# A change to a kernel

A Trainium2 kernel in raw Bass. Each change is traced through the code before it is run; then its result is given, and at the end why.

## The inputs

From the reference program:

~~~python
kernel_name = 'mk_perceiver_d2_seqx_r4_8c0ce6'
~~~

The reference program's inputs, by name, type and shape:

~~~text
x: float32 [2, 256, 256]
ctx_1024: float32 [2, 4096, 256]
mask_1x1xSxS2_ik1: int32 [1, 1, 256, 4096]
L0_xattn_wq: float32 [256, 256]
L0_xattn_wk: float32 [256, 256]
L0_xattn_wv: float32 [256, 256]
L0_xattn_wo: float32 [256, 256]
L0_xattn_rel_bias: float32 [32, 16]
L0_attn_W_in: float32 [256, 1024]
L0_attn_conv_w: float32 [512, 1, 4]
L0_attn_conv_b: float32 [512]
L0_attn_W_x: float32 [512, 33]
L0_attn_A_log: float32 [512, 16]
L0_attn_D_param: float32 [512]
L0_attn_W_out: float32 [512, 256]
L0_ffn_W_r: float32 [256, 256]
L0_ffn_W_k: float32 [256, 256]
L0_ffn_W_v: float32 [256, 256]
L0_ffn_mu_r: float32 [256]
L0_ffn_mu_k: float32 [256]
L1_xattn_Wq: float32 [256, 256]
L1_xattn_bq: float32 [256]
L1_xattn_Wk: float32 [256, 256]
L1_xattn_bk: float32 [256]
L1_xattn_Wv: float32 [256, 256]
L1_xattn_bv: float32 [256]
L1_xattn_Wo: float32 [256, 256]
L1_xattn_bo: float32 [256]
L1_attn_time_decay: float32 [256]
L1_attn_time_first: float32 [256]
L1_attn_key_w: float32 [256, 256]
L1_attn_value_w: float32 [256, 256]
L1_attn_recep_w: float32 [256, 256]
L1_attn_out_w: float32 [256, 256]
L1_ffn_w_gate: float32 [1024, 256]
L1_ffn_w_up: float32 [1024, 256]
L1_ffn_w_down: float32 [256, 1024]
~~~

## The kernel

This version passes the check below. Parts that the changes do not touch are left out, as marked.

~~~python
from contextlib import ExitStack
import numpy as np
import concourse.bass as bass
from concourse import mybir
F32 = mybir.dt.float32
BF16 = mybir.dt.bfloat16
I32 = mybir.dt.int32
ALU = mybir.AluOpType
ACT = mybir.ActivationFunctionType
AX = mybir.AxisListType
B, T, D = 2, 256, 256
S = 4096
H, DH = 16, 16
R = B * T
RT = R // 128
KC = D // 128
CH = 512
NCH = B * S // CH
HG = 4
NG = H // HG
NT = S // 128
QT = NT // 4
VW = DH + 1
ROWS = 6 * DH
KROWS = ROWS + 3
DI = 512
DC = DI // 128
NS = 16
NB = 32
TW = 384
RW = 640
VEC = 640
FI = 1024
FC = FI // 128
MASKED = -1e20
MASKED_BF16 = -(173 / 128) * 2.0 ** 66
PIECES = 16
SUMMED = PIECES + 13
KEEP = SUMMED + 1
KEPT = KEEP + 4
SHOWN = KEPT + 4
LOWEST = -3.0e38
ROUND = 12582912.0
EPS = 1e-5
UNITS = 2 * HG * (S // CH)
STEPS = 2 * NG
UNITS_AT = (((1, 1, 1),) + ((1, 2, 2), (1, 1, 2)) * 6 + ((1, 0, 1), (1, 1, 2), (0, 0, 1)),
            ((1, 2, 1), (1, 2, 1), (1, 2, 1), (1, 2, 2)) * 3 + ((1, 2, 1), (0, 0, 1), (1, 1, 2), (1, 1, 2)))
OWN = 13
ROWS_AT = 14
def total(L, j0, j1):
    return sum(map(sum, UNITS_AT[L][j0:j1]))
LEAD = [total(L, OWN, NT // 2) for L in range(2)]
DONE = [total(L, OWN, ROWS_AT) for L in range(2)]
def units_at(L, k, j, part):
    first = total(L, OWN if j >= OWN else 0, j) + sum(UNITS_AT[L][j][:part])
    first, k = (first, k + 2) if j >= OWN else (first + LEAD[L], k + 1)
    return [(k, first + m) for m in range(UNITS_AT[L][j][part] if k < STEPS else 0)]
def rows_before(L, k):
    return min(UNITS * (k + 1) + DONE[L], UNITS * STEPS)
def bank_turn(L, n):
    return n + max(0, n - DONE[L]) // UNITS
def masked_by_act(k, i):
    return i % 2 == 1 and i % 8 != 1
def masked_upto(k, i):
    return sum(masked_by_act(kk, ii) for kk in range(k + 1) for ii in range(i + 1 if kk == k else NT))
def unit(u):
    q, r = divmod(u, UNITS // 4)
    hh, r = divmod(r, 4)
    tt, c2 = divmod(r, 2)
    return q, hh, tt, 2 * q + c2
def build(nc, A, out):
    ctx = ExitStack()
    with ctx:
        def sb(name, shape, dt):
            return ctx.enter_context(nc.sbuf_tensor(name, shape, dt))
        sems = {}
        def sem(name):
            if name not in sems:
                sems[name] = ctx.enter_context(nc.semaphore(name))
            return sems[name]
        k_dram = [nc.dram_tensor(f"k_parts{L}", (H, 3 * DH, B * S), BF16, kind="Internal").ap() for L in range(2)]
        v_dram = [nc.dram_tensor(f"v_ones{L}", (NG, 128, B * NT * HG * VW), F32, kind="Internal").ap() for L in range(2)]
        q_dram = [nc.dram_tensor(f"q_parts{L}", (3, H * DH, R), BF16, kind="Internal").ap() for L in range(2)]
        keep_dram = nc.dram_tensor("keep_rows", (4, 128), F32, kind="Internal").ap()
        bias_dram = nc.dram_tensor("bias_vectors", (H, 128 + 2 * VEC), F32, kind="Internal").ap()
        x = sb("x", [128, RT, D], F32)
        xn = sb("xn", [128, RT, D], F32)
        xnT = sb("xnT", [128, KC, R], F32)
        wo_pad = sb("wo_pad", [128, NG, D], F32)
        identf = sb("identf", [128, 128], F32)
        identb = sb("identb", [128, 128], BF16)
        lessb = sb("lessb", [128, 128], BF16)
        zsel = sb("zsel", [128, HG], F32)
        onesf = sb("onesf", [128, 128], F32)
        bcself = sb("bcself", [96, 32], F32)
        bcsel = sb("bcsel", [96, 32], BF16)
        stats = sb("stats", [128, RT, 6], F32)
        mv = sb("mv", [128, RT, 2], F32)
        vare = sb("vare", [128, RT], F32)
        nhalf = sb("nhalf", [128, RT], F32)
        rstd = sb("rstd", [128, RT], F32)
        mx = sb("mx", [128, 8, 8], F32)
        mneg = sb("mneg", [128, 8], F32)
        mres = sb("mres", [128, 8], F32)
        mparts = sb("mparts", [128, 3, 8], BF16)
        zr = sb("zr", [128, 64], F32)
        cols = sb("cols", [128, 64], F32)
        fsc = sb("fsc", [128, 48], F32)
        acoef = sb("acoef", [128, DC * NS], F32)
        Kz = [sb(f"Kz{b}", [128, HG, S], BF16) for b in range(B)]
        Tz = sb("Tz", [128, H * 3 * CH], BF16)
        Vz = sb("Vz", [128, B, NT * HG * VW], F32)
        Qz = sb("Qz", [128, H * R], BF16)
        Pz = sb("Pz", [128, 8960], F32)
        OT = sb("OT", [128, NG, R], F32)
        PS = ctx.enter_context(nc.psum_tensor("PS", [128, 8, 512], F32))
        K0, K1 = (Kz[b][:, :, :].rearrange("p h s -> p (h s)").bitcast(F32) for b in range(B))
        Vf = Vz[:, :, :].rearrange("p a b -> p (a b)")
        Qf = Qz[:, :].bitcast(F32)
        OTf = OT[:, :, :].rearrange("p g r -> p (g r)")
        junk = Pz[:, 8192:8960].bitcast(BF16).rearrange("p (a n) -> p a n", a=3)
        def probs(i):
            return Pz[:, 1024 * (i % 4):1024 * (i % 4) + 1024]
        def tile3(zone, o, c, n):
            return zone[:, o:o + c * n].rearrange("p (c n) -> p c n", c=c)
        Tf = Tz[:, 0:4 * S].bitcast(F32)
        ctxf = [tile3(Tf, 1024 * n, KC, CH) for n in range(4)]
        def ctxb(L, i, s):
            return Pz[:, 1024 * s:1024 * s + 1024].rearrange("p (k s) -> p k s", k=KC) if L else ctxf[(2 * i + s) % 4]
        def ctx_sem(L, i, s):
            return (sem(f"kv_ctx{s}"), 16 * (i + NCH // 4 + 1)) if L else (sem(f"kv_ctx{(2 * i + s) % 4}"), 16 * ((2 * i + s) // 4 + 1))
        def kb(s, half, part):
            o = 2048 + 1536 * s + 256 * (3 * half + part)
            return Pz[:, o:o + 256].bitcast(BF16)
        def kres(half):
            return Pz[:, 5120 + 512 * half:5632 + 512 * half]
        def vb(s):
            return Pz[:, 6144 + 1088 * s:6144 + 1088 * s + 1088].rearrange("p (g w) -> p g w", g=NG)
        wk = [tile3(Tf, 4096, KC, D), tile3(K0, 0, KC, D)]
        wv = [tile3(Tf, 4608, KC, D), tile3(K0, 512, KC, D)]
        wq = [tile3(Tf, 5120, KC, D), tile3(Pz, 1536, KC, D)]
        win = tile3(K0, 1536, KC, 2 * DI)
        wx = tile3(K0, 3584, DC, 2 * NS + 1)
        wout = tile3(K0, 3716, DC, D)
        wr = tile3(Pz, 0, KC, D)
        wkey = tile3(Pz, 512, KC, D)
        wval = tile3(Pz, 1024, KC, D)
        relb = Pz[0:NB, 0:H]
        onehot = Pz[0:NB, 64:64 + 2 * VEC]
        bvec = OTf[0:H, 128:128 + 2 * VEC]
        bpad = Tf[0:H, 5632:5632 + 128 + 2 * VEC]
        bias_rows = Tz[:, 4 * S:4 * S + 2 * HG * RW].bitcast(F32).rearrange("p (h n) -> p h n", n=RW)
        bias_cols = Tz[:, 4 * S + 2 * HG * RW:4 * S + 2 * HG * (RW + TW)].bitcast(F32).rearrange("p (h n) -> p h n", n=TW)
        bjunk = Pz[:, 8320:8320 + CH].bitcast(BF16).rearrange("p (a n) -> p a n", a=2)
        qf = [tile3(K1, 0, 2, R), tile3(Pz, 2048, 2, R)]
        qr = [tile3(K1, 1024, 2, R), tile3(Pz, 3072, 2, R)]
        qpart = [[tile3(z, o + 512 * a, 2, R // 2).bitcast(BF16) for a in range(3)] for z, o in ((K1, 2048), (Qf, 2560))]
        bo_row = Pz[:, 8640:8896]
        maskall = Tz[:, 0:4 * S]
        masks = Tz[:, 0:2 * S].rearrange("p (t s) -> p t s", t=2)
        maskTs = Tz[:, 2 * S:4 * S].rearrange("p (i t) -> p i t", i=NT)
        pairs = maskTs.rearrange("p (i two) t -> p i two t", two=2)
        qsel = Tz[:, 22528:22528 + 3 * HG * ROWS].rearrange("p (n r) -> p n r", r=ROWS)
        keepcol = cols[:, 52:54]
        keepcolq = cols[:, 54:56]
        keeprow = Pz[:, 6144:6144 + T]
        keepq = Pz[:, 8192:8192 + T]
        rowsum = Pz[:, 4096:8192].rearrange("p (t s) -> p t s", t=2)
        shown = Pz[:, 4096:8192].bitcast(I32).rearrange("p (i t) -> p i t", t=T)
        gateq = Tz[:, 4 * S:4 * S + KC * FI].rearrange("p (k n) -> p k n", k=KC)
        upq = Tz[:, 4 * S + KC * FI:4 * S + 2 * KC * FI].rearrange("p (k n) -> p k n", k=KC)
        downq = Tz[:, 4 * S + 2 * KC * FI:4 * S + 2 * KC * FI + FC * D].rearrange("p (k n) -> p k n", k=FC)
        maski = [Pz[:, 4096 + 1024 * s:5120 + 1024 * s].bitcast(I32) for s in range(2)]
        XW = T + 3
        xin = K1[:, 0:DC * B * XW].rearrange("p (m b t) -> p m b t", m=DC, b=B)
        xc = tile3(K1, 2072, DC, R)
        uu = tile3(K1, 4120, DC, R)
        dt = K1[:, 6168:6680]
        abar = [PS[:, 2 + m_ % 2, :] for m_ in range(DC)]
        dbx = [tile3(Vf, 2048, DC, R), tile3(K1, 2072, DC, R)]
        res = tile3(Qf, 0, DC, R)
        Bc = [Qf[:, 2048:2560], Qf[:, 2560:3072]]
        tmp = Qf[:, 3072:3584]
        tmp2 = Qf[:, 3584:4096]
        hc = tile3(OTf, 0, DC, R)
        bcp = Tz[0:96, 24064:24576]
        bt32 = Pz[0:32, 8320:8576].bitcast(BF16)
        yg = tile3(K1, 0, DC, R)
        ysum = [PS[:, m_, :] for m_ in range(2)] + \
            [Tz[:, 4 * S + 1024 * m_:4 * S + 1024 * m_ + 1024].bitcast(F32) for m_ in range(2)]
        xr = tile3(Vf, 0, KC, R)
        xk = tile3(Vf, 1024, KC, R)
        rg = tile3(Vf, 2048, RT, D)
        ka = tile3(Qf, 0, KC, R)
        kq = tile3(Qf, 1024, KC, R)
        gated = tile3(Qf, 2048, RT, D)
        CB, CD, CW = 0, 4, 8
        CMR, CMK, CNR, CNK = 24, 26, 28, 30
        CBQ, CBK, CBV = 32, 34, 36
        CTD, CTF, CDP = 40, 42, 44
        def col(c):
            return cols[:, c:c + 1]
        block = ctx.enter_context(nc.Block())
        chain = [0]
        def mark(i_):
            chain[0] += 1
            i_.then_inc(sem("dve_chain"), 1)
        def settle(e):
            e.wait_ge(sem("dve_chain"), chain[0])
        def link(e, i_):
            mark(i_)
            settle(e)
        def kv_load(e, L, i, s):
            e.dma_start(ctxb(L, i, s), A["ctxT"][bass.ds(2 * i + s, 1)].rearrange("o p k s -> (o p) k s"))\
                .then_inc(ctx_sem(L, i, s)[0], 16)
        def kv_load_ahead(e, L, i, s):
            e.wait_ge(sem("kv_vps"), 2 * (2 * i + s + NCH * L + 1))
            kv_load(e, L, i + 1, s)
        def kv_store(e, L, i, s):
            c = 2 * i + s
            for half in range(2):
                e.wait_ge(sem(f"kv_lo{half}"), c + NCH * L + 2)
                for part in range(3):
                    dst = k_dram[L].rearrange("h (a d) s -> h a d s", a=3)[8 * half:8 * half + 8, part, :, bass.ds(c * CH, CH)]
                    e.dma_start(dst, kb(s, half, part)).then_inc(sem(f"kv_kstored{s}"), 16)
            e.wait_ge(sem("kv_vcopied"), 4 * (c + NCH * L) + 6)
            w = 4 * HG * VW
            g0 = 1 - L
            e.dma_start(v_dram[L].rearrange("g p w -> p g w")[:, g0:NG, bass.ds(c * w, w)], vb(s)[:, g0:NG, :])\
                .then_inc(sem(f"kv_vstored{s}"), 16)
        def kv_pe(e, L, i, s, between=None):
            c = 2 * i + s + NCH * L
            e.wait_ge(*ctx_sem(L, i, s))
            for half in range(2):
                e.wait_ge(sem(f"kv_lo{half}" if L else f"kv_res{half}"), c + 1)
                for k in range(KC):
                    m = e.matmul(PS[:, 4 + half, :], wk[L][:, k, half * 128:half * 128 + 128], ctxb(L, i, s)[:, k, :],
                                 start=(k == 0), stop=(k == KC - 1))
                m.then_inc(sem(f"kv_kps{half}"), 1)
                if between:
                    between(2 * half)
                e.wait_ge(sem("kv_vcopied"), 4 * c + 2 * half + 2)
                for st in range(2):
                    t = 2 * half + st
                    for k in range(KC):
                        m = e.matmul(PS[:, 6, st * D:st * D + D], ctxb(L, i, s)[:, k, t * 128:t * 128 + 128], wv[L][:, k, :],
                                     start=(k == 0), stop=(k == KC - 1))
                m.then_inc(sem("kv_vps"), 1)
                if between:
                    between(2 * half + 1)
        def kv_value_tile(s, half, st):
            t = 2 * half + st
            to = vb(s).rearrange("p g (t h w) -> p g t h w", t=4, w=VW)[:, :, t, :, 0:DH]
            return to, PS[:, 6, st * D:st * D + D].rearrange("p (g h d) -> p g h d", g=NG, d=DH)
        def kv_own_values(c, half, st):
            b, t = divmod(4 * c + 2 * half + st, NT)
            return Vz[:, b, t * HG * VW:(t + 1) * HG * VW].rearrange("p (h w) -> p h w", w=VW)[:, :, 0:DH]
        def kv_act_hi(e, L, i, s, half):
            c = 2 * i + s + NCH * L
            if half == 0:
                e.wait_ge(sem(f"kv_kstored{s}"), 96 * (i + NCH // 2 * L + 1))
            e.wait_ge(sem(f"kv_kps{half}"), c + 1)
            e.activation(kb(s, half, 0), PS[:, 4 + half, :], ACT.Identity,
                         bias=col(CBK + half) if L else 0.0).then_inc(sem(f"kv_hi{half}"), 1)
# ... lines 266 to 280 left out
        def kv_act_mid(e, i, s, half):
            c = 2 * i + s
            e.wait_ge(sem(f"kv_res{half}"), c + 2)
            e.activation(kb(s, half, 1), kres(half), ACT.Identity).then_inc(sem(f"kv_mid{half}"), 1)
        def kv_pe_less(e, i, s, half, part):
            e.wait_ge(sem(f"kv_{('hi', 'mid')[part]}{half}"), 2 * i + s + NCH + 1)
            e.matmul(PS[:, 4 + half, :], lessb[:, :], kb(s, half, part), start=False, stop=(part == 1),
                     skip_group_check=True).then_inc(sem(f"kv_res{half}"), 1)
        def kv_act_rest(e, i, s, half, part):
            e.wait_ge(sem(f"kv_res{half}"), 2 * (2 * i + s) + NCH + 1 + part)
            e.activation(kb(s, half, part), PS[:, 4 + half, :], ACT.Identity, bias=col(CBK + half))\
                .then_inc(sem(f"kv_{('hi', 'mid', 'lo')[part]}{half}"), 1)
# ... lines 293 to 303 left out
        def kv_dve(e, i, s, between=None):
            c = 2 * i + s
            for half in range(2):
                if between and half == 0:
                    between(0)
                e.wait_ge(sem(f"kv_hi{half}"), c + 1)
# ... lines 310 to 316 left out
        def kv_pool(e, i, s):
            c = 2 * i + s
            for half in range(2):
                e.wait_ge(sem(f"kv_mid{half}"), c + 1)
                e.tensor_tensor(kb(s, half, 2), kres(half), kb(s, half, 1), ALU.subtract)\
                    .then_inc(sem(f"kv_lo{half}"), 1)
        def kv_begin(e, L):
            for s in range(2):
                v = vb(s).rearrange("p g (t w) -> p g t w", w=VW)
                for g in range(NG):
                    e.memset(v[:, g, :, DH:VW], 1.0).then_inc(sem("kv_ones"), 1)
            if L == 0:
                e.memset(Vf.rearrange("p (t w) -> p t w", w=VW)[:, :, DH:VW], 1.0).then_inc(sem("kv_ones"), 1)
            e.wait_ge(sem("kv_ones"), 2 * NG * (L + 1) + 1)
        def kv_credits(e):
            for half in range(2):
                e.sem_inc(sem(f"kv_res{half}"), 1)
                e.sem_inc(sem(f"kv_lo{half}"), 1)
            e.sem_inc(sem("kv_vcopied"), 2)
            for s in range(2):
                e.sem_inc(sem(f"kv_kstored{s}"), 96)
                e.sem_inc(sem(f"kv_vstored{s}"), 16)
# ... lines 339 to 357 left out
        def ln_pool(e, k):
            for h in range(2):
                e.wait_ge(sem("ln_var"), 2 * k + h + 1)
                e.tensor_tensor(rstd[:, 2 * h:2 * h + 2], vare[:, 2 * h:2 * h + 2], nhalf[:, 2 * h:2 * h + 2], ALU.pow)\
                    .then_inc(sem("ln_rstd"), 1)
        def keep_busy(e, n, bank=6):
            for _ in range(n):
                e.matmul(PS[:, bank, :].rearrange("p (a n) -> p a n", n=128), identb[:, :],
                         identb[:, :].unsqueeze(1).broadcast_to([128, 4, 128]), start=True, stop=True,
                         skip_group_check=True)
        def ln_pe(e, k):
            for r in range(RT):
                e.wait_ge(sem("ln_norm"), RT * k + r + 1)
                for c in range(KC):
                    m = e.transpose(PS[:, c, r * 128:r * 128 + 128], xn[:, r, c * 128:c * 128 + 128], identf[:, :])
                    if r == RT - 1:
                        m.then_inc(sem("ln_tps"), 1)
            if k:
                keep_busy(e, 5)
        def ln_act(e, k):
            e.wait_ge(sem("ln_tps"), 2 * k + 1)
            e.activation(xnT[:, 0, :], PS[:, 0, :], ACT.Identity).then_inc(sem("ln_T"), 1)
        def q_pe(e, L, k):
            e.wait_ge(sem("ln_T"), 2 * (k + 1))
            e.wait_ge(sem(f"ld_wq{L}"), 16)
            for half in range(2):
                for c in range(KC):
                    m = e.matmul(PS[:, 2 + half, :], wq[L][:, c, half * 128:half * 128 + 128], xnT[:, c, :],
                                 start=(c == 0), stop=(c == KC - 1))
                m.then_inc(sem("q_ps"), 1)
        def q_dve_first(e):
            for half in range(2):
                e.wait_ge(sem("q_ps"), half + 1)
                mark(e.tensor_copy(qf[0][:, half, :], PS[:, 2 + half, :]))
            settle(e)
            e.tensor_copy(qpart[0][0], qf[0]).then_inc(sem("q_part"), 1)
            e.wait_ge(sem("q_part"), 1)
            link(e, e.tensor_tensor(qr[0], qf[0], qpart[0][0], ALU.subtract))
            e.tensor_copy(qpart[0][1], qr[0]).then_inc(sem("q_part"), 1)
            e.wait_ge(sem("q_part"), 2)
            e.tensor_tensor(qpart[0][2], qr[0], qpart[0][1], ALU.subtract).then_inc(sem("q_part"), 1)
        def q_dve_scaled(e, half):
            e.wait_ge(sem("q_ps"), 2 + half + 1)
            mark(e.scalar_tensor_tensor(out=qf[1][:, half, :].rearrange("p (b t) -> p b t", b=B),
                                        in0=PS[:, 2 + half, :].rearrange("p (b t) -> p b t", b=B),
                                        scalar=col(CBQ + half), in1=keepq.unsqueeze(1).broadcast_to([128, B, T]),
                                        op0=ALU.add, op1=ALU.mult))
        def q_dve_parts(e, half):
            f, r = qf[1][:, half, :], qr[1][:, half, :]
            p = [qpart[1][a][:, half, :] for a in range(3)]
            n = 3 + 3 * half
            settle(e)
            e.tensor_copy(p[0], f).then_inc(sem("q_part"), 1)
            e.wait_ge(sem("q_part"), n + 1)
            link(e, e.tensor_tensor(r, f, p[0], ALU.subtract))
            e.tensor_copy(p[1], r).then_inc(sem("q_part"), 1)
            e.wait_ge(sem("q_part"), n + 2)
            e.tensor_tensor(p[2], r, p[1], ALU.subtract).then_inc(sem("q_part"), 1)
        QBANK = (0, 1, 2, 0)
        def q_pool_tables(e):
            e.memset(qsel, 0.0).then_inc(sem("c_pool"), 1)
            e.wait_ge(sem("c_pool"), 4)
            own = identb[:, 0:HG * DH].rearrange("p (h d) -> p h d", d=DH).unsqueeze(2)
            for part, (r0, n) in enumerate(((0, 3), (3, 2), (5, 1))):
                to = qsel.rearrange("p (h a) (r d) -> p h a r d", a=3, d=DH)[:, :, part, r0:r0 + n, :]
                e.tensor_copy(to, own.broadcast_to([128, HG, n, DH])).then_inc(sem("c_pool"), 1)
        def q_pe_place(e, hh):
            if hh == 0:
                e.wait_ge(sem("c_pool"), 7)
            if hh == 3:
                e.wait_ge(sem("q_loaded0"), 6 * 16 + 24)
            for part in range(3):
                e.wait_ge(sem("q_part"), 3 + part + 1)
                m = e.matmul(PS[0:ROWS, QBANK[hh], :], qsel[:, 3 * hh + part, :], qpart[1][part][:, 0, :],
                             start=(part == 0), stop=(part == 2))
            m.then_inc(sem("q_ps"), 1)
        def q_act_place(e):
            for hh in range(HG):
                e.wait_ge(sem("q_ps"), 4 + hh + 1)
                e.activation(Qz[0:ROWS, hh * R:hh * R + R], PS[0:ROWS, QBANK[hh], :], ACT.Identity)\
                    .then_inc(sem("q_loaded0"), 24)
        def q_store_first(e):
            for part in range(3):
                e.wait_ge(sem("q_part"), part + 1)
                e.dma_start(q_dram[0][part].rearrange("(h p) r -> p h r", h=2), qpart[0][part])\
                    .then_inc(sem("q_stored"), 16)
        def q_store_half(e, half):
            for part in range(3):
                e.wait_ge(sem("q_part"), 3 + 3 * half + part + 1)
                e.dma_start(q_dram[1][part].rearrange("(h p) r -> h p r", h=2)[half], qpart[1][part][:, half, :])\
                    .then_inc(sem("q_stored"), 16)
        def q_load(e, L, g):
            e.wait_ge(sem("q_stored"), 3 * 16 * (2 + g // 2 if L else 1))
            for rows, part in enumerate([0, 0, 0, 1, 1, 2]):
                to = Qz[DH * rows:DH * rows + DH, HG * R * g:HG * R * g + HG * R].rearrange("p (h r) -> p h r", h=HG)
                of = q_dram[L][part, HG * DH * g:HG * DH * g + HG * DH, :].rearrange("(h d) r -> d h r", d=DH)
                e.dma_start(to, of).then_inc(sem(f"q_loaded{g}"), 16)
        UBANK = (4, 5, 7)
        def at_group(g, scale, more=0):
            return g[0] * scale + (g[1] * scale + more)
        def at_step(L, g, b, scale, more=0):
            return at_group(g, 2 * scale, (2 * NG * L + b) * scale + more)
        def at_load_keys(e, L, g, b, q):
            w = S // 4
            for rows in (3 * DH, 2 * DH, DH):
                r0 = {3: 0, 2: 3, 1: 5}[rows // DH] * DH
                src = k_dram[L][bass.ds(at_group(g, HG), HG), 0:rows, b * S + q * w:b * S + q * w + w]
                e.dma_start(Kz[b][r0:r0 + rows, :, q * w:q * w + w], src.rearrange("h r s -> r h s"))\
                    .then_inc(sem(f"at_k{b}{q}"), 16)
        def at_load_values(e, L, g, b, q):
            w = QT * HG * VW
            o = b * NT * HG * VW + q * w
            src = v_dram[L][bass.ds(at_group(g, 1), 1), :, o:o + w].rearrange("g p w -> (g p) w")
            e.dma_start(Vz[:, b, q * w:q * w + w], src).then_inc(sem(f"at_v{b}{q}"), 16)
        def at_load(e, L, g, b, also=None):
            for q in range(4):
                e.wait_ge(sem("at_pv"), at_step(L, g, b, NT, QT * (q + 1) + 4 - 2 * NT))
                at_load_keys(e, L, g, b, q)
                at_load_values(e, L, g, b, q)
                if also:
                    also(q)
        def unit_bank(L, k, u):
            return UBANK[bank_turn(L, UNITS * k + u) % 3]
        def rows_bank(L, k):
            return UBANK[(rows_before(L, k) + k) % 3]
        def at_count(L, k, scale, more=0):
            return (STEPS * L + k) * scale + more
        def at_pe_unit(e, L, k, u, bank=None):
            g, b = divmod(k, 2)
            q, hh, tt, c = unit(u)
            if u % (UNITS // 4) == 0:
                e.wait_ge(sem(f"at_k{b}{q}"), 48 * (NG * L + g + 1))
            if L == 1 and k == 0:
                if u < UNITS // 4 and u % 4 == 0:
                    e.wait_ge(sem("q_loaded0"), 6 * 16 + 24 * (u // 4 + 1))
            elif b == 0 and u == 0:
                e.wait_ge(sem(f"q_loaded{g}"), 6 * 16 * (L + 1))
            n = UNITS * k + u
            since = (n - DONE[L]) % UNITS if n >= UNITS + DONE[L] else UNITS
            if since == 2:
                e.wait_ge(sem("at_qrows"), at_count(L, k - 1, 2, 2))
            else:
                e.wait_ge(sem("at_seen"), at_count(L, k, UNITS, u + 1 + (since < 2)))
            o = (HG * g + hh) * R + b * T + tt * 128
            e.matmul(PS[:, unit_bank(L, k, u) if bank is None else bank, :], Qz[0:ROWS, o:o + 128],
                     Kz[b][0:ROWS, hh, c * CH:c * CH + CH], start=True, stop=True).then_inc(sem("at_unit"), 1)
        def at_pe_rows(e, L, k):
            e.wait_ge(sem("at_mparts"), at_count(L, k, 1, 1))
            e.wait_ge(sem("at_seen"), at_count(L, 0, UNITS, rows_before(L, k) + 1))
            for hh in range(HG):
                p0 = 96 - 32 * (hh // 2)
                for tt in range(2):
                    o = (hh % 2) * T + tt * 128
                    m = e.matmul(PS[p0:p0 + 3, rows_bank(L, k), o:o + 128], mparts[:, :, 2 * hh + tt], identb[:, :],
                                 start=True, stop=True)
            m.then_inc(sem("at_rows"), 1)
        def at_pe_scores(e, L, k, i):
            g, b = divmod(k, 2)
            if i == 0:
                e.wait_ge(sem("at_qrows"), at_count(L, k, 2, 2))
            e.wait_ge(sem("at_exp"), at_count(L, k, NT, i + 1))
            for hh in range(HG):
                bank = 2 * (i % 2) + hh // 2
                o = (hh % 2) * T
                if L == 1 and hh % 2 == 0 and i % 2 and not masked_by_act(k, i):
                    e.matmul(PS[:, bank, :].rearrange("p (h t) -> p h t", h=2), identb[:, :],
                             maskTs[:, i:i + 1, :].broadcast_to([128, 2, T]), start=True, stop=False,
                             skip_group_check=True)
                elif hh == 0 and L == 1 and i % 2:
                    e.wait_ge(sem("at_masked"), masked_upto(k, i))
                q = (HG * g + hh) * R + b * T
                m = e.matmul(PS[:, bank, o:o + T], Kz[b][0:KROWS, hh, i * 128:i * 128 + 128], Qz[0:KROWS, q:q + T],
                             start=(L == 0 or i % 2 == 0), stop=True, skip_group_check=True)
            m.then_inc(sem("at_scores"), 1)
        def at_pe_values(e, L, k, i):
            g, b = divmod(k, 2)
            if i == 0:
                e.wait_ge(sem("at_ocopied"), at_count(L, k, 1, 2))
            if i % QT == 0:
                if L == g == 0:
                    e.wait_ge(sem("kv_vcopied"), 4 * NCH + 2)
                else:
                    e.wait_ge(sem(f"at_v{b}{i // QT}"), 16 * (NG * L + g))
            if L == 1 and i % 2 == 0:
                e.wait_ge(sem("at_capped"), at_count(0, k, NT // 2, i // 2 + 1))
            else:
                e.wait_ge(sem("at_exp"), at_count(L, k, NT, i + 3))
            for hh in range(HG):
                o = (i * HG + hh) * VW
                m = e.matmul(PS[32 * hh:32 * hh + VW, 6, 0:T], Vz[:, b, o:o + VW],
                             probs(i)[:, hh * T:hh * T + T], start=(i == 0), stop=(i == NT - 1),
                             skip_group_check=True)
            m.then_inc(sem("at_pv"), 1)
        def at_pe_units(e, L, k, j, part):
            for kk, u in units_at(L, k, j, part):
                at_pe_unit(e, L, kk, u)
        def at_pe_step(e, L, k):
            for j in range(NT // 2):
                if j == ROWS_AT and k + 1 < STEPS:
                    at_pe_rows(e, L, k + 1)
                for part in range(2):
                    at_pe_units(e, L, k, j, part)
                    if j < NT // 2 - 1:
                        at_pe_scores(e, L, k, 2 * j + 2 + part)
                    elif k + 1 < STEPS:
                        at_pe_scores(e, L, k + 1, part)
                if k == STEPS - 1:
                    fin_pe_early(e, L, j)
                for part in range(2):
                    at_pe_values(e, L, k, 2 * j + part)
                at_pe_units(e, L, k, j, 2)
        def at_dve_unit(e, L, k, u, bank=None):
            g, b = divmod(k, 2)
            q, hh, tt, c = unit(u)
            ps = PS[:, unit_bank(L, k, u) if bank is None else bank, :]
            if L == 0 and b == 0 and u == 0:
                e.wait_ge(sem("bias_rows"), 16 * (g + 1))
            e.wait_ge(sem("at_unit"), at_count(L, k, UNITS, u + 1))
            to = mx[:, 2 * hh + tt, c:c + 1]
            if L == 0 and c == 0:
                o = RW - CH - 128 * (1 - tt)
                e.sem_inc(sem("at_turn"), 1)
                e.tensor_tensor_reduce(bjunk[:, u // 2 % 2, :], ps, bias_rows[:, hh, o:o + CH][:, ::-1], 1.0, LOWEST,
                                       ALU.add, ALU.max, to).then_inc(sem("at_seen"), 1)
            elif L == 0:
                e.tensor_reduce(to, ps, AX.X, ALU.max).then_inc(sem("at_seen"), 1)
            else:
                e.sem_inc(sem("at_turn"), 1)
                e.tensor_tensor_reduce(junk[:, u % 3, :], ps, masks[:, tt, c * CH:c * CH + CH], 1.0, LOWEST,
                                       ALU.add, ALU.max, to).then_inc(sem("at_seen"), 1)
        def at_dve_bias(e, k, i):
            if k % 2 == 0 and i == 0:
                e.wait_ge(sem("bias_cols"), 16 * (k // 2 + 1))
            t0 = 128 if i == 2 else 0
            o = TW // 3 * i
            e.wait_ge(sem("at_scores"), at_count(0, k, NT, i + 1))
            for half in range(2):
                ps = PS[:, 2 * (i % 2) + half, :].rearrange("p (h t) -> p h t", t=T)[:, :, t0:T]
                e.tensor_tensor(ps, ps, bias_cols[:, 2 * half:2 * half + 2, o:o + T - t0][:, :, ::-1], ALU.add)\
                    .then_inc(sem("at_biased"), 1)
        def at_dve_units(e, L, k, j, part):
            for kk, u in units_at(L, k, j, part):
                at_dve_unit(e, L, kk, u)
        def at_dve_step(e, L, k):
            for j in range(NT // 2):
                if j == OWN and k + 1 < STEPS:
                    at_dve_top(e, L, k + 1)
                for part in range(2):
                    at_dve_units(e, L, k, j, part)
                    if L == 0 and j == 0 and part == 0:
                        at_dve_bias(e, k, 2)
                    if L == 0 and j == NT // 2 - 1 and k + 1 < STEPS:
                        at_dve_bias(e, k + 1, part)
                at_dve_units(e, L, k, j, 2)
        def at_dve_top(e, L, k):
            e.wait_ge(sem("at_seen"), at_count(L, k, UNITS, UNITS + 3))
            e.tensor_reduce(mneg[:, :], mx[:, :, :], AX.X, ALU.max, negate=True).then_inc(sem("at_top"), 1)
            e.wait_ge(sem("at_top"), at_count(L, k, 4, 1))
            e.tensor_reduce(mparts[:, 0, :], mneg[:, :].unsqueeze(2), AX.X, ALU.max).then_inc(sem("at_top"), 1)
            e.wait_ge(sem("at_top"), at_count(L, k, 4, 2))
            e.tensor_tensor(mres[:, :], mneg[:, :], mparts[:, 0, :], ALU.subtract).then_inc(sem("at_top"), 1)
            e.wait_ge(sem("at_top"), at_count(L, k, 4, 3))
            e.tensor_reduce(mparts[:, 1, :], mres[:, :].unsqueeze(2), AX.X, ALU.max).then_inc(sem("at_top"), 1)
            e.wait_ge(sem("at_top"), at_count(L, k, 4, 4))
            e.tensor_tensor(mparts[:, 2, :], mres[:, :], mparts[:, 1, :], ALU.subtract)\
                .then_inc(sem("at_mparts"), 1)
        def at_act_rows(e, L, k):
            g, b = divmod(k, 2)
            e.wait_ge(sem("at_rows"), at_count(L, k, 1, 1))
            for m_ in range(2):
                p0 = 96 - 32 * m_
                o = (HG * g + 2 * m_) * R
                to = Qz[96:99, o:o + 2 * R].rearrange("p (h r) -> p h r", h=2)
                e.activation(to[:, :, b * T:b * T + T], PS[p0:p0 + 3, rows_bank(L, k), :].rearrange("p (h t) -> p h t", h=2),
                             ACT.Identity).then_inc(sem("at_qrows"), 1)
        def at_act_out(e, L, k):
            g, b = divmod(k, 2)
            e.wait_ge(sem("at_pv"), at_count(L, k, NT, NT + 4))
            if L == 1:
                e.wait_ge(sem("wq_done"), 1)
            e.activation(OT[:, g, b * T:b * T + T], PS[:, 6, 0:T], ACT.Identity).then_inc(sem("at_ocopied"), 1)
        def at_act_step(e, L, k):
            for i in range(NT):
                if i == NT - 2 and k + 1 < STEPS:
                    at_act_rows(e, L, k + 1)
                e.wait_ge(sem("at_scores"), at_count(L, k, NT, i + 1))
                e.wait_ge(sem("at_pv"), at_count(L, k, NT, i + 1))
                if i == 2 and k == 0:
                    for s in range(2):
                        e.wait_ge(sem(f"kv_kstored{s}"), 96 * (NCH // 2 * (L + 1) + 1))
                        e.wait_ge(sem(f"kv_vstored{s}"), 16 * (NCH // 2 * (L + 1) + 1))
                if L == 0 and i < 3:
                    for half in range(2):
                        e.wait_ge(sem("at_biased"), at_count(0, k, 6, 2 * i + half + 1))
                        m = e.activation(probs(i)[:, half * 512:half * 512 + 512], PS[:, 2 * (i % 2) + half, :], ACT.Exp)
                else:
                    m = e.activation(probs(i), PS[:, 2 * (i % 2):2 * (i % 2) + 2, :].rearrange("p a n -> p (a n)"), ACT.Exp)
                m.then_inc(sem("at_exp"), 1)
                if L == 1 and i + 2 < NT and masked_by_act(k, i + 2):
                    e.wait_ge(sem("at_exp"), at_count(L, k, NT, i + 3))
                    e.activation(PS[:, 2:4, :].rearrange("p a (h t) -> p (a h) t", h=2),
                                 maskTs[:, i + 2:i + 3, :].broadcast_to([128, HG, T]), ACT.Identity)\
                        .then_inc(sem("at_masked"), 1)
                if i == 1 and k:
                    at_act_out(e, L, k - 1)
                if i == 8 and L == 1 and k == STEPS - 1:
                    tm_act_decay(e)
        def at_pool(e):
            e.wait_ge(sem("mask_done"), SHOWN)
            for k in range(STEPS):
                for i in range(0, NT, 2):
                    e.wait_ge(sem("at_exp"), at_count(1, k, NT, i + 3))
                    to = probs(i).bitcast(I32).rearrange("p (h t) -> p h t", h=HG)
                    e.tensor_tensor(to, to, shown[:, i // 2:i // 2 + 1, :].broadcast_to([128, HG, T]), ALU.mult)\
                        .then_inc(sem("at_capped"), 1)
        def at_begin(e):
            e.sem_inc(sem("at_seen"), 3)
            e.sem_inc(sem("at_exp"), 2)
            e.sem_inc(sem("at_pv"), 4)
            e.sem_inc(sem("at_ocopied"), 2)
        def bias_table(g, more, width):
            of = bias_dram[bass.ds(at_group(g, HG), HG)]
            return bass.AP(of.tensor, of.offset + more, [[1, 128], [128 + 2 * VEC, HG], [1, width]])
        def bias_load_rows(e, g, first=False):
            if not first:
                e.wait_ge(sem("at_seen"), at_step(0, (g[0], g[1] - 1), 1, UNITS, UNITS // 4 + 3))
            e.dma_start(bias_rows, bias_table(g, 0, RW)).then_inc(sem("bias_rows"), 16)
        def bias_load_cols(e, g, first=False):
            if not first:
                e.wait_ge(sem("at_biased"), at_step(0, (g[0], g[1] - 1), 1, 6, 6))
            e.dma_start(bias_cols, bias_table(g, 128 + VEC + 1, TW)).then_inc(sem("bias_cols"), 16)
        def at_load_all(e):
            with e.Fori(1, NG) as g:
                at_load(e, 1, (g, 0), 0)
                at_load(e, 1, (g, 0), 1)
        def at_load_all_and_masks(e):
            for g in range(1, NG):
                def masks_of(b):
                    return (lambda q: mask_load(e, 8 * (g - 1) + 4 * b + q)) if g < 3 else None
                bias_load_rows(e, (0, g))
                at_load(e, 0, (0, g), 0, masks_of(0))
                bias_load_cols(e, (0, g))
                at_load(e, 0, (0, g), 1, masks_of(1))
        WQ_AT = 12
        def at_pe(e, L):
            if L == 1:
                for u in range(UNITS):
                    at_pe_unit(e, L, 0, u)
                    if u in (3, 7):
                        q_pe_place(e, 2 + u // 4)
                    if u == WQ_AT:
                        for j in range(3):
                            wq_pe(e, j)
            for u in range(DONE[L]):
                at_pe_unit(e, L, 1, u)
            at_pe_rows(e, L, 0)
            e.wait_ge(sem("at_ones"), B * HG * (L + 1))
            for u in range(DONE[L], DONE[L] + 2):
                at_pe_unit(e, L, 1, u)
            for i in range(2):
                at_pe_scores(e, L, 0, i)
            for u in range(DONE[L] + 2, LEAD[L]):
                at_pe_unit(e, L, 1, u)
            for k in range(STEPS):
                at_pe_step(e, L, k)
        def at_dve(e, L):
            if L == 1:
                for u in range(UNITS):
                    at_dve_unit(e, L, 0, u)
                    if u == WQ_AT:
                        for j in range(3):
                            wq_dve(e, j)
            at_dve_top(e, L, 0)
            if L == 1:
                q_dve_parts(e, 1)
            for u in range(DONE[L] + 2):
                at_dve_unit(e, L, 1, u)
            if L == 0:
                for i in range(2):
                    at_dve_bias(e, 0, i)
            for u in range(DONE[L] + 2, LEAD[L]):
                at_dve_unit(e, L, 1, u)
            for k in range(STEPS):
                at_dve_step(e, L, k)
        EARLY = (0, 1, 2)
        def early_units(do, e, i, s, cuts):
            def between(place):
                for k in range(*cuts[place:place + 2]):
                    u = UNITS // 4 * (i - 4) + 8 * s + k
                    do(e, 0, 0, u, EARLY[u % 3])
            return between
        def at_act_ones(e, b, hh):
            e.activation(Kz[b][ROWS:KROWS, hh, :], onesf[ROWS:KROWS, 0:1].broadcast_to([3, S]), ACT.Identity)\
                .then_inc(sem("at_ones"), 1)
        def at_pool_ones(e, b, hh):
            e.memset(Kz[b][ROWS:KROWS, hh, :], 1.0).then_inc(sem("at_ones"), 1)
        def at_act(e, L):
            if L == 1:
                e.wait_ge(sem("rows_proj"), PROJ["ssm"] + RT)
                e.wait_ge(sem("mask_done"), KEPT)
                for hh in range(HG):
                    for b in range(B):
                        at_act_ones(e, b, hh)
                shown_act(e)
                table_of(e, ACT.Exp)
            at_act_rows(e, L, 0)
            for k in range(STEPS):
                at_act_step(e, L, k)
            at_act_out(e, L, STEPS - 1)
        FIN_PARTS = [(g, 0, R) for g in range(NG - 1)] + [(NG - 1, 0, T), (NG - 1, T, R)]
        FIN_ROWS = [(g, r) for g in range(NG) for r in range(RT) if (g, r) < (NG - 1, RT // 2)]
        zwide = Tz[:, 22528:22528 + 2 * R].bitcast(F32)
        def fin_pe_sums(e, L, n):
            g, lo, hi = FIN_PARTS[n]
            e.wait_ge(sem("at_ocopied"), at_count(L, 2 * g + 2 * hi // R, 1, 2))
            e.wait_ge(sem("fin_o"), len(FIN_PARTS) * L + n)
            for r in range((hi - lo) // 128):
                m = e.matmul(PS[:, 7, r * HG:r * HG + HG], OT[:, g, lo + r * 128:lo + r * 128 + 128], zsel[:, :],
                             start=True, stop=True)
            m.then_inc(sem("fin_z"), 1)
        def fin_pe_spread(e, L, n):
            g, lo, hi = FIN_PARTS[n]
            e.wait_ge(sem("fin_zwide"), len(FIN_PARTS) * L + n + 1)
            for r in range((hi - lo) // 128):
                m = e.matmul(PS[:, 7, r * 128:r * 128 + 128], zwide[:, r * 128:r * 128 + 128], identf[:, :],
                             start=True, stop=True)
            m.then_inc(sem("fin_zb"), 1)
        def fin_pe_rows(e, L, g, r):
            e.wait_ge(sem("fin_o"), len(FIN_PARTS) * L + g + 1 + (g == NG - 1 and r >= RT // 2))
            m = e.matmul(PS[:, 4 + r // 2, (r % 2) * D:(r % 2) * D + D], OT[:, g, r * 128:r * 128 + 128],
                         wo_pad[:, g, :], start=(g == 0 and r % 2 == 0), stop=(g == NG - 1), skip_group_check=True)
            if g == NG - 1:
                m.then_inc(sem("fin_proj"), 1)
        def fin_pe_early(e, L, j):
            if j == 1:
                if L == 1:
                    e.wait_ge(sem("tm_exponents"), 1)
                e.wait_ge(sem("ld_small"), 16 * 7)
                e.wait_ge(sem(f"ld_wo{L}"), 64)
            if 1 <= j < 9:
                (fin_pe_sums, fin_pe_spread)[(j - 1) % 2](e, L, (j - 1) // 2)
            if 5 <= j:
                for g, r in FIN_ROWS[2 * (j - 5):2 * (j - 5) + 2]:
                    fin_pe_rows(e, L, g, r)
        def fin_pe(e, L):
            fin_pe_sums(e, L, 4)
            keep_busy(e, 3)
            fin_pe_spread(e, L, 4)
            keep_busy(e, 4)
            for r in range(RT // 2, RT):
                fin_pe_rows(e, L, NG - 1, r)
            keep_busy(e, 8)
# ... lines 810 to 820 left out
        def fin_dve_early(e, L):
            if L == 1:
                tm_dve_exponents(e)
            for n in range(4):
                fin_dve_part(e, L, n)
        def fin_dve_add(e, L, rr):
            e.wait_ge(sem("fin_proj"), RT * L + 2 * rr + 2)
            xx = x[:, 2 * rr:2 * rr + 2, :]
            mark(e.tensor_tensor(xx, xx, PS[:, 4 + rr, :].rearrange("p (r d) -> p r d", r=2), ALU.add))
        def fin_dve(e, L):
            fin_dve_add(e, L, 0)
            fin_dve_part(e, L, 4)
            settle(e)
            ln_half(e, 1 + 3 * L, 0)
            fin_dve_add(e, L, 1)
            settle(e)
            ln_half(e, 1 + 3 * L, 1)
        PROJ = {"ssm": 0, "mix": RT, "tm": 2 * RT}
        def proj_pe(e, lhs, w, n, ready, count):
            for m_ in range(n):
                e.wait_ge(sem(ready), count + m_ + 1)
                for r in range(RT):
                    m = e.matmul(PS[:, 2 + r // 2, (r % 2) * D:(r % 2) * D + D], lhs(m_, r), w[:, m_, :],
                                 start=(m_ == 0 and r % 2 == 0), stop=(m_ == n - 1), skip_group_check=True)
                    if m_ == n - 1:
                        m.then_inc(sem("rows_proj"), 1)
        def proj_dve(e, name, k):
            for rr in range(RT // 2):
                e.wait_ge(sem("rows_proj"), PROJ[name] + 2 * rr + 2)
                xx = x[:, 2 * rr:2 * rr + 2, :]
                link(e, e.tensor_tensor(xx, xx, PS[:, 2 + rr, :].rearrange("p (r d) -> p r d", r=2), ALU.add))
                ln_half(e, k, rr)
        def ssm_slots(e, slot):
            slot(0, 0, first=True)
            slot(0, 1)
            with e.Fori(1, NS // 2 - 1) as i:
                slot(i, 0)
                slot(i, 1)
            slot(NS // 2 - 1, 0)
            slot(NS // 2 - 1, 1, more=False)
        def ssm_pe(e):
# ... lines 862 to 883 left out
            def spread_b(n):
                e.wait_ge(sem("ssm_hc"), 4 * n + 4)
                e.wait_ge(sem("ssm_bcopied"), n + 1)
                e.matmul(PS[:, 7, :], bcsel[0:96, bass.ds(n, 1)].broadcast_to([96, 128]), bcp,
                         start=True, stop=True).then_inc(sem("ssm_b"), 1)
            def spread_c(n, more):
                e.wait_ge(sem("ssm_hc"), 4 * n + 8)
                if more:
                    e.wait_ge(sem("ssm_bcopied"), n + 3)
                e.matmul(PS[:, 7, :], bcsel[0:96, bass.ds(n + NS, 1)].broadcast_to([96, 128]), bcp,
                         start=True, stop=True).then_inc(sem("ssm_c"), 1)
            def slot(i, s, first=False, more=True):
# ... lines 896 to 898 left out
                def between(place):
                    if place == 0 and not first:
                        kv_pe_less(e, *((i, 0) if s else (i - 1, 1)), 1, 1)
                    if place == 1:
# ... lines 903 to 916 left out
        def table_of(e, f):
            e.activation(fsc[:, 47:48], onesf[:, 0:1], f)
# ... lines 919 to 942 left out
            def copy_b(n, s):
                e.wait_ge(sem("ssm_b"), n + 1)
                e.wait_ge(sem("ssm_bfree"), 4 * (n + 1))
                e.activation(Bc[s], PS[:, 7, :], ACT.Identity).then_inc(sem("ssm_bcopied"), 1)
            def decays(n, ms):
                for m_ in ms:
                    e.wait_ge(sem("ssm_scan"), 4 * n + m_ + 1)
                    e.activation(v3(abar[m_])[:, :, 1:T], v3(dt)[:, :, 1:T], ACT.Exp,
                                 scale=acoef[:, bass.ds(n * DC + m_, 1)]).then_inc(sem("ssm_abar"), 1)
# ... lines 952 to 980 left out
            def inputs(n, s):
                for m_ in range(DC):
                    e.wait_ge(sem("ssm_bcopied"), n + 2)
                    e.wait_ge(sem("ssm_hc"), 4 * n + m_ + 1)
                    e.tensor_tensor(dbx[s][:, m_, :], uu[:, m_, :], Bc[s], ALU.mult).then_inc(sem("ssm_bfree"), 1)
            def slot(i, s, first=False, more=True):
                if more:
                    inputs(2 * i + s + 1, 1 - s)
                for m_ in range(2, DC):
                    e.wait_ge(sem("ssm_hc"), 4 * (2 * i + s) + m_ + 9)
                    e.tensor_tensor(ysum[m_], ysum[m_], hc[:, m_, :], ALU.add).then_inc(sem(f"ssm_hfree{m_}"), 1)
# ... lines 992 to 1030 left out
            def scans(n, s):
                for m_ in range(DC):
                    e.wait_ge(sem("ssm_abar"), 4 * n + m_ + 1)
                    e.wait_ge(sem("ssm_bfree"), 4 * (n + 2) + m_ + 1)
                    e.tensor_tensor_scan(dbx[s][:, m_, :], abar[m_], dbx[s][:, m_, :], 0.0, ALU.mult, ALU.add)\
                        .then_inc(sem("ssm_scan"), 1)
            def outputs(n, s):
                for m_ in range(DC):
                    e.wait_ge(sem("ssm_scan"), 4 * n + m_ + 3)
                    e.wait_ge(sem("ssm_c"), n + 1)
                    e.wait_ge(sem(f"ssm_hfree{m_}"), n + 1)
                    e.tensor_tensor(hc[:, m_, :], dbx[s][:, m_, :], PS[:, 7, :], ALU.mult).then_inc(sem("ssm_hc"), 1)
# ... lines 1043 to 1055 left out
        def mask_load(e, p):
            if p >= 2:
                e.wait_ge(sem("mask_done"), p - 1)
            e.dma_start(maski[p % 2], A["mask_pieces"][p]).then_inc(sem(f"mask_ld{p % 2}"), 16)
# ... lines 1060 to 1085 left out
        def shown_act(e):
            e.wait_ge(sem("wq_done"), 3)
            for h in range(4):
                e.activation(shown[:, 4 * h:4 * h + 4, :], pairs[:, 4 * h:4 * h + 4, 0, :], ACT.Identity,
                             scale=-1.0 / MASKED_BF16, bias=1.0).then_inc(sem("mask_done"), 1)
        def mask_keep(e):
            e.wait_ge(sem("mask_done"), KEEP)
            e.wait_ge(sem("mask_done"), KEEP + 1)
            for t in range(4):
                e.dma_start(keep_dram[t].unsqueeze(1), cols[:, 52 + t:53 + t]).then_inc(sem("keep_moved"), 16)
            e.wait_ge(sem("keep_moved"), 64)
            e.dma_start(keeprow, keep_spread(0)).then_inc(sem("keep_moved"), 16)
        def keep_spread(t):
            return bass.AP(keep_dram.tensor, keep_dram.offset + 128 * t, [[0, 128], [1, T]])
# ... lines 1100 to 1153 left out
        AW = T + 1
# ... lines 1155 to 1167 left out
        def fb(t):
            return t.unsqueeze(1).broadcast_to([128, B, T])
        def v3(t):
            return t.rearrange("p (b t) -> p b t", b=B)
        def tm_dve_exponents(e):
            def step(i_):
                link(e, i_)
# ... lines 1175 to 1186 left out
            def step(i_):
                link(e, i_)
# ... lines 1189 to 1198 left out
        def tm_act_decay(e):
            e.wait_ge(sem("tm_exponents"), 1)
            for t, of in zip((e1, e2, e1b, e2b), xe):
                e.activation(t.rearrange("p c t -> p (c t)"), of.rearrange("p c t -> p (c t)"), ACT.Exp).then_inc(sem("tm_factors"), 1)
# ... lines 1203 to 1214 left out
        def tm_act(e):
            for m_ in range(2):
                e.wait_ge(sem("tm_r"), m_ + 1)
                e.activation(rs[:, m_, :], PS[:, 4 + m_, :], ACT.Sigmoid).then_inc(sem("tm_rs"), 1)
        def tm_dve(e):
            link(e, e.memset(aa[:, :, :, 0:1], 0.0))
            def did(i_):
                mark(i_)
                return chain[0]
            def needs(n):
                e.wait_ge(sem("dve_chain"), n)
# ... lines 1226 to 1231 left out
            def scan(c, b):
                needs(made[c])
                return did(e.tensor_tensor_scan(aa[:, c, b, 1:AW], e1b[:, c, :], d1[:, c, b * T:b * T + T], 0.0,
                                                ALU.mult, ALU.add))
            def weigh(c, n):
                needs(n)
                return did(e.tensor_tensor(v3(t1[:, c, :]), aa[:, c, :, 0:T], fb(e1[:, c, :]), ALU.mult))
            def with_own(c, n):
                needs(n)
                return did(e.tensor_tensor(t1[:, c, :], t1[:, c, :], t2[:, c, :], ALU.add))
            def received(c, n):
                needs(n)
                e.wait_ge(sem("tm_rs"), c + 1)
                e.tensor_tensor(t1[:, c, :], t1[:, c, :], rs[:, c, :], ALU.mult).then_inc(sem("tm_w"), 1)
# ... lines 1246 to 1257 left out
        WQ = [("w_down", downq), ("w_gate", gateq), ("w_up", upq)]
        wsum, wmean, wscale = fsc[:, 0:3], fsc[:, 3:6], fsc[:, 6:9]
        def wq_load(e, j):
            e.dma_start(wst[j], A[WQ[j][0]]).then_inc(sem(f"wq_ld{j}"), 16)
        def wq_act(e):
            for j in range(3):
                e.wait_ge(sem(f"wq_ld{j}"), 16)
                to = WQ[j][1].rearrange("p k n -> p (k n)")
                e.activation(to, wst[j], ACT.Abs, accum_out=wsum[:, j:j + 1]).then_inc(sem("wq_sum"), 1)
# ... lines 1267 to 1276 left out
        def wq_pe(e, j):
            e.wait_ge(sem("wq_sum"), j + 1)
            e.wait_ge(sem("kv_vcopied"), 8 * NCH + 2)
            e.wait_ge(sem("c_pool"), 3)
            e.matmul(PS[:, 6, 256 + j:257 + j], onesf[:, :], wsum[:, j:j + 1], start=True, stop=True)\
                .then_inc(sem("wq_ps"), 1)
        def wq_dve(e, j):
            e.wait_ge(sem("wq_ps"), 3)
            e.tensor_scalar(wmean[:, j:j + 1], PS[:, 6, 256 + j:257 + j], 1.0 / (D * FI), EPS, ALU.mult, ALU.max)\
                .then_inc(sem("dve_chain"), 1)
            chain[0] += 1
            settle(e)
            e.reciprocal(wscale[:, j:j + 1], wmean[:, j:j + 1]).then_inc(sem("wq_scale"), 1)
# ... lines 1290 to 1301 left out
            def step(i_):
                link(e, i_)
            def scales(v, am, rs_, iv):
                step(e.tensor_reduce(am, v, AX.X, ALU.max, apply_absolute_value=True))
                step(e.tensor_scalar(am, am, EPS, None, ALU.max))
                step(e.reciprocal(rs_, am))
                step(e.tensor_scalar(rs_, rs_, 127.0, None, ALU.mult))
# ... lines 1309 to 1323 left out
            def product(r):
                s = r % 2
                e.wait_ge(sem("ff_up"), r + 1)
                e.wait_ge(sem("ff_silu"), r + 1)
                e.scalar_tensor_tensor(out=hf[r], in0=PS[:, 4 * s + 2:4 * s + 4, :].rearrange("p a n -> p (a n)"),
                                       scalar=usc[:, r:r + 1], in1=hf[r], op0=ALU.mult, op1=ALU.mult)\
                    .then_inc(sem("ff_h"), 1)
# ... lines 1331 to 1351 left out
        def ff_dve_out(e, r):
            s = r % 2
            e.wait_ge(sem("ff_down"), r + 1)
            e.scalar_tensor_tensor(out=y[:, r, :], in0=PS[:, 4 * s + 1, 0:D], scalar=dsc[:, r:r + 1], in1=x[:, r, :],
                                   op0=ALU.mult, op1=ALU.add).then_inc(sem("ff_y"), 1)
# ... lines 1357 to 1406 left out
            def hidden(r):
                e.wait_ge(sem("ff_clip"), r + 3)
                if r >= 2:
                    e.wait_ge(sem("ff_htps"), r - 1)
                e.activation(hq[r % 2], ha, ACT.Identity, bias=minus_round).then_inc(sem("ff_quant"), 1)
            e.wait_ge(sem("ff_scales"), 1)
            def silu(r):
                s = r % 2
                e.wait_ge(sem("ff_gate"), r + 1)
                e.activation(hf[r], PS[:, 4 * s:4 * s + 2, :].rearrange("p a n -> p (a n)"), ACT.Silu,
                             scale=gsc[:, r:r + 1]).then_inc(sem("ff_silu"), 1)
# ... lines 1418 to 1700 left out
def kernel(**inputs):
# ... lines 1702 to 1706 left out
    def halves(w, n):
        return w.reshape(n, 128, -1).transpose(1, 0, 2)
    def column(v, n):
        return v.reshape(n, 128).T
    def padded_bv(v):
        o = _np.zeros((4, 32, NG), _np.float32)
        o[:, 0:DH, :] = v.reshape(NG, HG, DH).transpose(1, 2, 0)
        return o.reshape(128, NG)
    def heads(w):
        return w.reshape(NG, HG, DH, D).transpose(1, 2, 0, 3)
# ... lines 1717 to 1731 left out
    arrays = {
# ... lines 1733 to 1739 left out
        "bcsel": _np.tile(_np.eye(32, dtype=_np.float32), (3, 1)),
# ... lines 1741 to 1757 left out
    for name, v in arrays.items():
        v = _np.ascontiguousarray(v)
        given[f"in_{name}"] = v
        aps[name] = nc.dram_tensor(f"in_{name}", v.shape, _mybir.dt.from_np(v.dtype), kind="ExternalInput").ap()
    out = nc.dram_tensor("out_rows", (RT, 128, D), _mybir.dt.float32, kind="ExternalOutput").ap()
# ... lines 1763 to 1767 left out
~~~

## The check

Each version is built for the chip and then run in the instruction-level simulator with its race detector on. The run must end, and the outputs must be finite and agree with the reference within bounds. A version can fail by a data race, a semaphore race, a deadlock, NaN or inf, wrong values, a read of memory that it has not written, or a refusal by the build. The simulator fills memory that was never written with NaN and refuses most reads of bytes that still belong to an earlier tile.

## Change 1, to the kernel above

~~~diff
--- before.py
+++ after.py
@@ -61,7 +61,7 @@
 def bank_turn(L, n):
     return n + max(0, n - DONE[L]) // UNITS
 def masked_by_act(k, i):
-    return i % 2 == 1 and i % 8 != 1
+    return i % 2 == 1
 def masked_upto(k, i):
     return sum(masked_by_act(kk, ii) for kk in range(k + 1) for ii in range(i + 1 if kk == k else NT))
 def unit(u):
@@ -561,11 +561,11 @@
                         at_pe_scores(e, L, k, 2 * j + 2 + part)
                     elif k + 1 < STEPS:
                         at_pe_scores(e, L, k + 1, part)
+                at_pe_units(e, L, k, j, 2)
                 if k == STEPS - 1:
                     fin_pe_early(e, L, j)
                 for part in range(2):
                     at_pe_values(e, L, k, 2 * j + part)
-                at_pe_units(e, L, k, j, 2)
         def at_dve_unit(e, L, k, u, bank=None):
             g, b = divmod(k, 2)
             q, hh, tt, c = unit(u)
~~~

### Trace

1. Hunk 1 makes `masked_by_act(k, i)` true for every odd i, so i = 1, 9, 17, 25 are added. It touches `masked_upto`, the wait on `at_masked` in `at_pe_scores`, the identity-matmul mask there, the `start` flag context, and the ScalarE mask write into PSUM banks 2 and 3. Hunk 2 moves the third group of units (`at_pe_units(e, L, k, j, 2)`) ahead of `fin_pe_early` and the two `at_pe_values` calls. It touches banks 4, 5, 7 and 6, and `at_seen`, `at_qrows`, `at_k`, `at_pv`.

2. Hunk 2, bank turns. `unit_bank` depends on the unit number only, and the order of units on TensorE stays the same. Each unit still waits `at_seen` for the unit three back (credit 3). VectorE's unit order is unchanged. Scores use banks 0 to 3 and values use bank 6, so the move brings no new bank overlap.

3. Hunk 2, can a unit now wait on something the delayed values feed? The tightest case is L=0, j=14. `UNITS_AT[0][13]` = (1,0,1), so DONE[0] = 2. At j=14 parts 0 and 1 issue units 2 and 3 (since 0 and 1), and part 2 issues units 4 and 5. Unit 4 has since = 2 and waits `at_qrows`, now before values 28 and 29. ScalarE gives `at_qrows` at i = 30, before its own waits of that trip. It must have passed i = 29, which needs `at_pv` at step base + 30. With the credit of 4 that is 26 values, 0 to 25, and those were issued by j = 12. Scores 29 went out at j=13. The wait is met.

4. Hunk 2, key loads. Units of step k+2 begin at j = 13, and LEAD[0] = 2+4+1 = 7, all in quarter 0. Quarter 0 is reloaded once `at_pv` shows 8 values of step k, done at j = 3. Units of k+1 read the other Kz buffer, whose loads need only values of step k-1. At j = 0 in step k all of those have been issued. The suspicion of a cycle closes at `QT * (q + 1) + 4 - 2 * NT`.

5. Hunk 2, L=1: `UNITS_AT[1][13]` = (0,0,1), DONE[1] = 1. At j=14, part 0 is unit 1 (since 0), part 1 is unit 2 (since 1), and part 2 is units 3 and 4, with since = 2 at unit 3. The `at_qrows` dependence is as in step 3: values 0 to 25 suffice.

6. Hunk 1, producer. ScalarE writes a mask only at `if L == 1 and i + 2 < NT and masked_by_act(k, i + 2)`, inside `for i in range(NT)`. The smallest odd target is i + 2 = 3, at i = 1. The last is 31, at i = 29. That makes 15 increments of `at_masked` per step. No printed line writes the mask for target i = 1.

7. Hunk 1, consumer. `masked_upto(0, 1)` was 0 with i = 1 excluded, and is now 1. Per step the count is 16 against the 15 increments. Formerly targets 3,5,7,11,... gave 12 in both. Does TensorE wait for i = 1? In `at_pe_scores(e, 1, 0, 1)` the first branch needs `not masked_by_act(k, i)`, now false. The `elif hh == 0 and L == 1 and i % 2` branch therefore runs `e.wait_ge(sem("at_masked"), 1)`.

8. Can that value 1 arrive? The first increment comes in `at_act_step(e, 1, 0)` at i = 1. Before it ScalarE runs `e.wait_ge(sem("at_scores"), at_count(L, k, NT, i + 1))`, with L=1, k=0: 8·32 + 2 = 258. Scores 0 of this layer raises the count to 257. The 258th increment sits on the last matmul of scores 1, behind the `at_masked` wait on TensorE's own stream. The write also waits `at_exp` for exp 1, which needs the same scores. TensorE waits for ScalarE and ScalarE for TensorE.

9. Is there a credit? `at_begin` raises `at_seen`, `at_exp`, `at_pv` and `at_ocopied`, not `at_masked`. Left-out lines cannot be checked, but no printed line gives `at_masked` a head start. Middle trips, such as target 9 written at i = 7 into banks 2 and 3 after exp 7, do have a producer. They are never reached.

10. Even with an unseen credit, scores 1 would run with `start=False` and no mask placed in its banks, a later fault in values. The cycle is met first and holds on every schedule. Layer 0 never uses `at_masked` and should run to its end, then the second layer's attention should stop at scores 1 of its first step. The forecast is a hang.

Verdict before the run: it deadlocks (chance of passing: 2 in 100).

### Result

The version deadlocked.

~~~text
DeadlockException: Deadlock detected!
simulate(): machine quiescent with 51 timeline(s) still parked — deadlock:
  core 0 I-13754: parked on SemWait { wait: SyncWait { sync_type: semaphore, id: 216, ant_name: Some("at_masked"), wait_mode: sem_ge_imm, wait_value: Some(1), wait_reg: None }, receive_overhead_ns: 29 }
  core 0 I-1378
~~~

## Trying a fix

Steps 6 to 8 found it: `at_masked` is parked at 1, the value `masked_upto(0, 1)` gives, with no producer for tile 1. The predicate must exclude the one odd tile that `i + 2` cannot reach, restoring its identity matmul and 15 counts per step.

~~~diff
--- before.py
+++ after.py
@@ -62,5 +62,5 @@
     return n + max(0, n - DONE[L]) // UNITS
 def masked_by_act(k, i):
-    return i % 2 == 1
+    return i % 2 == 1 and i > 1
 def masked_upto(k, i):
     return sum(masked_by_act(kk, ii) for kk in range(k + 1) for ii in range(i + 1 if kk == k else NT))
~~~

Tiles 3 to 31 get 15 increments and 15 counted masks per step. Tile 1 again sets the written-bits of banks 2 and 3 by its identity matmul, so the later `start=False` scores add to ScalarE's mask. The new risk is that those bits now serve 15 tiles rather than 3, with no printed writer clearing them between. The earlier units, hidden in layer 1 by the hang, wait on nothing the delayed values supply. Chance of passing: 93 in 100.

The patched version passed the check.

The run confirms that the counts agree and both layers end with right values; the patched version was not run on a chip. The patch cures the fault and adds no order beyond it. It gives up only tile 1 of the four added odd tiles: 9, 17 and 25 stay with ScalarE. The moved `at_pe_units` passed together with them, so neither hunk is proven alone.

## Why change 1 failed

The rule comes from the code: a wait needs an increment that does not itself depend on that wait. Before the change `i % 8 != 1` kept tile 1 out of both the waited count and ScalarE's targets, so its mask came from TensorE's own queue and needed no lookahead.

A chip would hang too: the Trainium skill's page on debugging hangs names unsatisfiable semaphore waits as a usual cause of a kernel hang.

The trace in hindsight. The forecast was right. Step 8 decided it, built on steps 6 and 7, all of which recount correctly.

Step 2 is false in "Each unit still waits `at_seen` for the unit three back". With since 0 or 1 the extra `(since < 2)` makes it the unit two back, and with since 2 the wait is on `at_qrows`. Step 4 says too much in "whose loads need only values of step k-1": in layer 0 `at_load_all_and_masks` puts the key loads behind the waits of `bias_load_rows`, `bias_load_cols` and `mask_load` in the same queue, on `at_seen`, `at_biased` and `mask_done`.

Step 9 left open an `at_masked` credit in unprinted lines; the park at value 1 rules it out. Step 10's wrong values behind such a credit were not run. The patched version keeps the moved `at_pe_units` and ends, so the closures of steps 3 to 5 stand in the simulator.

To carry over. When a predicate selects which tiles another engine prepares ahead, and both the producer loop and the waited count use it, check that the producer's lookahead (`i + 2` here) reaches the first selected tile before its consumer waits.
